# A change to a kernel

A Trainium2 kernel in raw Bass. Each change is traced through the code before it is run; then its result is given, and at the end why.

## The inputs

From the reference program:

~~~python
kernel_name = 'mk_prb_d1_jaxref_r4_5f0852'
~~~

The reference program's inputs, by name, type and shape:

~~~text
L0_attn_x: float32 [4, 512, 1024]
L0_attn_Wq: float32 [1024, 1024]
L0_attn_bq: float32 [1024]
L0_attn_Wk: float32 [1024, 1024]
L0_attn_bk: float32 [1024]
L0_attn_Wv: float32 [1024, 1024]
L0_attn_bv: float32 [1024]
L0_attn_Wo: float32 [1024, 1024]
L0_attn_bo: float32 [1024]
L0_ffn_gate_q: int32 [3584, 1024]
L0_ffn_gate_s: float32 [3584, 8]
L0_ffn_up_q: int32 [3584, 1024]
L0_ffn_up_s: float32 [3584, 8]
L0_ffn_down_q: int32 [1024, 3584]
L0_ffn_down_s: float32 [1024, 28]
~~~

## The kernel

This version passes the check below. Parts that the changes do not touch are left out, as marked.

~~~python
from contextlib import ExitStack
import numpy as np
import concourse.bass as bass
from concourse import mybir
F32 = mybir.dt.float32
F16 = mybir.dt.float16
I32 = mybir.dt.int32
ALU = mybir.AluOpType
ACT = mybir.ActivationFunctionType
AX_X = mybir.AxisListType.X
P = 128
HI, LO = 0, 1
BANK = 512
def build(nc, x_in, Wq, bq, Wk, bk, Wv, bv, Wo, bo, gate_q, gate_s, up_q, up_s, down_q, down_s, out):
    B, S, H = x_in.shape
    T = B * S
    KT = H // P
    DH = 32
    NH = H // DH
    TG = P // DH
    GROUPS = P // TG
    INTER = gate_q.shape[0]
    NI = INTER // P
    TT = T // P
    HALF = T // 2
    CHUNK = T // 4
    CT = CHUNK // P
    EPS = 1e-5
    THRESH = 0.001
    INV_SQRT_D = float(np.float32(1.0 / np.sqrt(DH)))
    W_SCALE = 64.0
    W_UNSCALE = 1.0 / W_SCALE
# ... lines 33 to 35 left out
    ctx_dram = nc.dram_tensor("ctx_scratch", [TT, P, TG, 2, KT, GROUPS], F16).ap()
    xt_dram = nc.dram_tensor("xt_scratch", [TT, P, 2, KT, P], F16).ap()
    with ExitStack() as whole:
        def sem(name):
            return whole.enter_context(nc.semaphore(name))
        def sb(stack, name, shape, dt):
            return stack.enter_context(nc.sbuf_tensor(name, shape, dt))
        ident32 = sb(whole, "ident32", [P, P], F32)
        ident16 = sb(whole, "ident16", [P, P], F16)
        bias_o = sb(whole, "bias_o", [P, KT], F32)
        psum = whole.enter_context(nc.psum_tensor("banks", [P, 8, BANK], F32))
        with ExitStack() as st:
# ... lines 48 to 53 left out
            stats = sb(st, "stats", [P, 2, 6], F32)
            ln_small = sb(st, "ln_small", [P, 8], F32)
            sums = sb(st, "sums", [P, 3, GROUPS], F32)
            with ExitStack() as s1:
                w_rows = sb(s1, "w_rows", [P, 4, H], F32)
# ... lines 59 to 66 left out
        LOWER = 74 * 1024
        lower = sb(whole, "lower", [P, LOWER // 4], F32)
        acc = sb(whole, "acc", [P, 2, KT, HALF], F32)
        xt = sb(whole, "xt", [P, TT, 2, KT, P], F16)
        gate_scale = sb(whole, "gate_scale", [P, NI, KT], F32)
        up_scale = sb(whole, "up_scale", [P, NI, KT], F32)
        down_scale = sb(whole, "down_scale", [P, KT, NI], F32)
        def carve(*wanted):
            at, views = 0, []
            for shape, dt in wanted:
                n = int(np.prod(shape))
                words = n // 2 if dt == F16 else n
                view = lower[:, at:at + words]
# ... lines 80 to 94 left out
        const_mem = sem("const_mem")
        const_ready = sem("const_ready")
        w_loaded = [sem(f"w_loaded{k}") for k in range(4)]
        w_turned = sem("w_turned")
        w_hi = sem("w_hi")
        w_lo = sem("w_lo")
        bias_loaded = sem("bias_loaded")
        bias_turned = sem("bias_turned")
        x_loaded = sem("x_loaded")
        ln_stats = sem("ln_stats")
        ln_mv = sem("ln_mv")
        ln_var = sem("ln_var")
        ln_std = sem("ln_std")
        ln_rstd = sem("ln_rstd")
        xn_ready = sem("xn_ready")
        x_turned = sem("x_turned")
        x_hi = sem("x_hi")
        x_lo = sem("x_lo")
        xt_stored = sem("xt_stored")
        unit_done = sem("unit_done")
        unit_copied = sem("unit_copied")
        unit_hi = sem("unit_hi")
        unit_lo = sem("unit_lo")
        k_turned = sem("k_turned")
        p_turned = [sem(f"p_turned{k}") for k in range(4)]
        batch_done = sem("batch_done")
        batch_out = [sem("batch_out_act"), sem("batch_out_dve")]
        s_done = sem("s_done")
        s_out = sem("s_out")
        row_max = sem("row_max")
        shifted = sem("shifted")
        exp_done = sem("exp_done")
        mask_done = sem("mask_done")
        sum_done = sem("sum_done")
        recip_done = sem("recip_done")
        norm_done = sem("norm_done")
        p_hi = sem("p_hi")
        p_lo = sem("p_lo")
        pv_done = sem("pv_done")
        ctx_hi = sem("ctx_hi")
        ctx_lo = sem("ctx_lo")
        ctx_stored = sem("ctx_stored")
        scales_loaded = sem("scales_loaded")
        xt_loaded = sem("xt_loaded")
        wo_loaded = [sem(f"wo_loaded{k}") for k in range(2)]
        wo_turned = sem("wo_turned")
        wo_hi = sem("wo_hi")
        wo_lo = sem("wo_lo")
        ctx_loaded = [sem(f"ctx_loaded{k}") for k in range(2)]
        proj_done = sem("proj_done")
        proj_out = sem("proj_out")
        q_loaded = [sem(f"q_loaded{k}") for k in range(3)]
        q_conv = [sem(f"q_conv{k}") for k in range(3)]
        q_ready = [sem(f"q_ready{k}") for k in range(3)]
        gu_done = sem("gu_done")
        gu_first = sem("gu_first")
        gu_added = sem("gu_added")
        silu_done = sem("silu_done")
        h_done = sem("h_done")
        h_hi = sem("h_hi")
        h_lo = sem("h_lo")
        down_done = sem("down_done")
        down_copied = sem("down_copied")
        down_added = sem("down_added")
        tail_done = sem("tail_done")
        tail_added = sem("tail_added")
        res_loaded = [sem(f"res_loaded{k}") for k in range(4)]
        y_stored = sem("y_stored")
        anchors = sem("anchors")
        def anchor(eng):
            eng.sem_inc(anchors, 1)
        block = whole.enter_context(nc.Block())
        GATE, UP, DOWN = 0, 1, 2
        Q, K, V = 0, 1, 2
        STEPS = [["S0"], ["S1"], ["S2"], ["S3"], ["X"], ["T4"], ["T5"], [], [], ["T6"], ["T7"], [], ["R0"], ["R1"],
                 ["R2"], ["R3"], ["V0"], ["V1"], [], ["V2"], ["V3"], [], [], []]
        QUARTERS = len(STEPS)
        STATS_AT, ROOT_AT, NORM_AT, SHIFT_AT, EXP_AT, MASK_AT, DIVIDE_AT, P_AT = 0, 2, 2, 3, 5, 7, 7, 8
        LAST_UNITS = (QUARTERS - 2) // 2
        def walk(eng, first, body):
            first()
            body(1)
            with eng.Fori(2, TT - 1) as i:
                body(i)
            body(TT - 1)
            body(TT)
        NEXT_NORM = 18
        def opening(weights, first_x, quarter, next_norm, next_x):
            first_x()
            for w in range(4):
                weights(w)
            for w in range(4, 3 * KT):
                weights(w)
                quarter(w - 4)
                if w == NEXT_NORM:
                    next_norm()
                if w == NEXT_NORM + 2:
                    next_x()
            for s in range(3 * KT - 4, 3 * KT):
                quarter(s)
        def steps_of(i, s):
            for name in STEPS[s]:
                kind, n = name[0], int(name[1:] or 0)
                if kind == "X":
                    if not isinstance(i, int) or i + 1 < TT:
                        yield kind, n
                elif kind == "R":
                    if projects(i):
                        yield kind, n
                else:
                    yield kind, n
        def wo_half(part, n2):
            n, k = n2 // 2, 4 * (n2 % 2)
            return wo_t[:, part, k:k + 4, n * P:(n + 1) * P]
        def wo_bank():
            return psum[:, 1, :].rearrange("p (k r) -> p k r", r=P)
        def output_bank(n):
            return n % 2 if n > KT else 0
        def projects(i):
            return not (isinstance(i, int) and i == TT)
        def wait_pos(eng, s, value):
            if not isinstance(value, int) or value > 0:
                eng.wait_ge(s, value)
        BATCH_BANK = 2
        def pair(n):
            return psum[:, 4 + 2 * n:6 + 2 * n, :].rearrange("p b c -> p (b c)")
        def rows_landed(w):
            return 16 * (w // 4 + 1) + 48 * max(0, w // 4 + 1 - 2 * KT // 4)
        def weight_pair(w):
            n = (4, 6, 2)[w % 3]
            return psum[:, n:n + 2, :].rearrange("p b c -> p (b c)")
        def batch_bank(m):
            return psum[:, BATCH_BANK + m % 2, :].bitcast(F16)
        def s_pair(k):
            return k % 2
        def v_pair(k):
            return (k + 1) % 2
        def block_of(k, r):
            src = pair(v_pair(k)).rearrange("p (g r a b) -> p r b a g", r=TG, a=KT, b=TG)
            return src[r * DH:(r + 1) * DH, r, :, :, :]
        def context_block(k, r, part):
            return ctx_parts[r * DH:(r + 1) * DH, :, part, :, 8 * k:8 * k + 8]
        def unit_view(u):
            return unit32[:, u % 2, :].rearrange("p (h d) -> p h d", d=DH)
        def stack_view(u, part):
            mat, x0 = u // 2, (u % 2) * (NH // 2)
            places = ((0, 1) if part == HI else (2, 3)) if mat == 0 else ((0, 2) if part == HI else (1, 3))
            return [stacks[:, mat, x0:x0 + NH // 2, n * DH:(n + 1) * DH] for n in places]
        k_turns = turned[:, K, :].rearrange("p (x t) -> p x t", t=P)
        def batch_matrix(m):
            return Q if m < 4 else V
        def batch_dest(eng, j, m):
            if batch_matrix(m) == Q:
                wait_pos(eng, s_done, j * 4)
            else:
                wait_pos(eng, pv_done, j * 4)
            return turned[:, batch_matrix(m), :].rearrange("p (t x) -> p t x", x=NH)\
                [:, :, 8 * (m % 4):8 * (m % 4) + 8]
        def batch_source(m):
            return batch_bank(m).rearrange("p (x t) -> p t x", t=P)
        FIRST_DOWN = 16
        EARLY = 16 - FIRST_DOWN // 2
        def downs(t, idx):
            if idx % 2:
                return
            if idx >= FIRST_DOWN and has_prev(t):
                yield 1, (idx - FIRST_DOWN) // 2
            if idx < FIRST_DOWN and not (isinstance(t, int) and t < 2):
                yield 2, EARLY + idx // 2
        def by_dve(d):
            return d % 4 == 0
        def slow_rank(d):
            return d - d // 4 - 1
        SLOTS = []
# ... lines 269 to 272 left out
        GU_SLOT = {unit: n for n, (kind, unit) in enumerate(SLOTS) if kind == "gu"}
        DOWN_SLOT = {unit: n for n, (kind, unit) in enumerate(SLOTS) if kind == "down"}
        def in_use(t, slot):
            kind, unit = SLOTS[slot]
            return kind == "gu" or not isinstance(t, int) or t >= 2 or (t == 1 and unit >= FIRST_DOWN)
        def is_first(slot):
            kind, unit = SLOTS[slot]
            return kind == "gu" and unit // 2 % 8 == 0
        def units_made(t, slot):
            before = (0, 32)[t] if isinstance(t, int) and t < 2 else 36 * t - 6
            return before + sum(in_use(t, n) for n in range(slot + 1))
        def adds_made(t, slot):
            before = (0, 28)[t] if isinstance(t, int) and t < 2 else 32 * t - 6
            return before + sum(in_use(t, n) and not is_first(n) for n in range(slot + 1))
        def has_prev(t):
            return not (isinstance(t, int) and t == 0)
        def has_next(t):
            return not (isinstance(t, int) and t == NI - 1)
        OUT = -1
        LEAD = 11
        TAIL = [(NI - 2, d) for d in range(EARLY, 16)] + [(NI - 1, d) for d in range(LEAD)]
        for d in range(LEAD, 16):
            TAIL += [(OUT, d - LEAD), (NI - 1, d)]
        TAIL += [(OUT, u) for u in range(16 - LEAD, TT)]
        def by_pool(item):
            return item[1] % 3 == 1 if item[0] == OUT else item[1] in (1, 3, 6, 9, 11, 14)
        TAIL_FROM = 12 * (NI - 2) + 6
        TAIL_POOL = [item for item in TAIL if by_pool(item)]
        TAIL_FAST = [item for item in TAIL if not by_pool(item)]
        def made_by(items, half):
            return 1 + max(n for n, (t, d) in enumerate(items) if t == NI - 1 and d // 8 == half)
        CONV_DOWN, CONV_GATE, CONV_UP = 7, 21, 27
        HI_AT0, HI_AT1 = 3, 13
        POOL_AT = {0: ("h", 0), 4: ("l", 0), 10: ("h", 1), 18: ("l", 1)}
        def gu_pair(n):
            return psum[:, 2 * n:2 * n + 2, :].rearrange("p b c -> p (b c)")
        def turned_weights(mat, t):
            if mat == DOWN:
                return down_t[:, :, :, :].rearrange("p a k o -> p (a k o)")[:, bass.ds((t % 2) * KT * P, KT * P)]
            return gu_t[:, mat, :, :].rearrange("p k o -> p (k o)")
        h_flat = h_parts.rearrange("p a b c d -> p (a b c d)")
        def h_part(t, half, part):
            return h_flat[:, bass.ds((t % 2) * (4 * HALF) + (half * 2 + part) * HALF, HALF)]
        def tiles(eng, body):
            body(0)
            body(1)
            with eng.Fori(2, NI - 1) as t:
                body(t)
            body(NI - 1)
        @block.tensor
        def _(pe):
            mm, turn = nc.tensor.matmul, nc.tensor.transpose
            pe.wait_ge(const_ready, 2)
            def weights(w):
                pe.wait_ge(w_loaded[w % 4], rows_landed(w))
                wait_pos(pe, w_hi, w - 2)
                wait_pos(pe, w_lo, w - 2)
                for k in range(KT):
                    last = turn(weight_pair(w)[:, k * P:(k + 1) * P], w_rows[:, w % 4, k * P:(k + 1) * P],
                                ident32[:])
                last.then_inc(w_turned, 1)
            def project(i, s):
# ... lines 335 to 347 left out
            def batch(j, m):
                mat = batch_matrix(m)
                if m % 4 == 0:
                    pe.wait_ge(unit_lo, j * 6 + (2 * mat + 2))
                wait_pos(pe, batch_out[m % 2], j * 4 + m // 2)
                for n in range(8):
                    last = turn(batch_bank(m)[:, n * P:(n + 1) * P], stacks[:, mat, 8 * (m % 4) + n, :], ident16[:])
                last.then_inc(batch_done, 1)
# ... lines 356 to 381 left out
            def first_quarter(s):
                pe.wait_ge(w_hi, 4 * (s // 4) + 4)
                pe.wait_ge(w_lo, 4 * (s // 4) + 4)
                project(0, s)
            def turn_wo(n2):
                n, half = n2 // 2, n2 % 2
                pe.wait_ge(wo_loaded[n % 2], 16 * (n // 2 + 1))
                if n2 == 0:
                    pe.wait_ge(unit_copied, TT * 6)
                else:
                    pe.wait_ge(wo_hi, n2)
                    pe.wait_ge(wo_lo, n2)
                for k in range(4):
                    last = turn(psum[:, 1, k * P:(k + 1) * P],
                                wo_rows[:, n % 2, (4 * half + k) * P:(4 * half + k + 1) * P], ident32[:])
                last.then_inc(wo_turned, 1)
            def output_unit(n, ks):
# ... lines 399 to 432 left out
            def first_tile():
                opening(weights, lambda: None, first_quarter, lambda: None, lambda: None)
                for m in range(4):
                    batch(0, m)
# ... lines 437 to 439 left out
            def pair_free(t, slot):
                tile_of, before = (t, slot - 3) if slot >= 3 else (t - 1, slot + 33)
                if slot < 3 and not has_prev(t):
                    return
                if not in_use(tile_of, before):
                    before -= 3
                if is_first(before):
                    unit = SLOTS[before][1]
                    pe.wait_ge(gu_first, tile_of * 4 + (2 * (unit // 16) + unit % 2 + 1))
                else:
                    pe.wait_ge(gu_added, adds_made(tile_of, before))
            def gate_up(t, idx):
                mat, g, half = idx // 16, idx // 2 % 8, idx % 2
                slot = GU_SLOT[idx]
                if idx in (0, 16):
                    pe.wait_ge(q_ready[mat], 16 * t + 16)
                pair_free(t, slot)
                for c in range(2):
                    for part in (HI, LO):
                        last = mm(psum[:, 2 * (slot % 3) + c, :], gu_t[:, mat, g, :],
                                  xt[:, (2 * half + c) * CT:(2 * half + c + 1) * CT, part, g, :],
                                  start=(part == HI), stop=(part == LO))
                last.then_inc(gu_done, 1)
            def down_fast(t, back, idx, d):
                slot = DOWN_SLOT[idx]
                down_operands(t - back, d)
                pair_free(t, slot)
                down_half(2 * (slot % 3), t - back, d, 0)
                down_half(2 * (slot % 3) + 1, t - back, d, 1).then_inc(gu_done, 1)
            def down_operands(t, d):
                if d == 0:
                    pe.wait_ge(q_ready[DOWN], 16 * t + 16)
                if d % 8 == 0:
                    pe.wait_ge(h_lo, t * 2 + (d // 8 + 1))
            def down_half(bank, t, d, c):
                half, ho = d // 8, d % 8
                weights = down_t[:, :, :, :].rearrange("p a k o -> p (a k o)")
                for part in (HI, LO):
                    at = (t % 2) * (4 * HALF) + ((half * 2 + part) * HALF + c * BANK)
                    last = mm(psum[:, bank, :], weights[:, bass.ds((t % 2) * (KT * P) + ho * P, P)],
                              h_flat[:, bass.ds(at, BANK)], start=(part == HI), stop=(part == LO))
                return last
            def down(t, d, n):
                down_operands(t, d)
                for c in range(2):
                    wait_pos(pe, down_copied, 2 * n + (c - 1))
                    down_half(6 + c, t, d, c).then_inc(down_done, 1)
            pe.wait_ge(proj_out, 4 * KT)
            pe.wait_ge(ctx_lo, TT * 4)
            pe.wait_ge(xt_loaded, 4 * 16)
            def tile(t):
                for idx in range(32):
                    gate_up(t, idx)
                    for back, d in downs(t, idx):
                        if by_dve(d):
                            down_fast(t, back, idx, d)
                        else:
                            down(t - back, d, 12 * (t - back) + slow_rank(d))
            tiles(pe, tile)
            pe.wait_ge(q_ready[DOWN], 16 * NI)
            fast = slow = 0
            def turn_out(u, pair_at, done, halves):
                for k in range(KT):
                    last = turn(psum[:, pair_at + k // 4, (k % 4) * P:(k % 4 + 1) * P],
                                acc[:, u // 8, k, (u % 8) * P:(u % 8 + 1) * P], ident32[:])
                    if k == KT - 1 or (halves and k == KT // 2 - 1):
                        last.then_inc(done, 1)
            for t, d in TAIL:
                pool_n = TAIL_FROM + slow
                if t == OUT and d % 8 == 0:
                    pe.wait_ge(down_added, 2 + TAIL_FROM + made_by(TAIL_POOL, d // 8))
                    pe.wait_ge(tail_added, made_by(TAIL_FAST, d // 8))
                if by_pool((t, d)):
                    if t == OUT:
                        pe.wait_ge(down_copied, 2 * pool_n)
                        turn_out(d, 6, down_done, True)
                    else:
                        down(t, d, pool_n)
                    slow += 1
                else:
                    if fast < 3:
                        pe.wait_ge(gu_added, adds_made(NI - 1, 33 + fast))
                    else:
                        pe.wait_ge(tail_added, fast - 2)
                    if t == OUT:
                        turn_out(d, 2 * (fast % 3), tail_done, False)
                    else:
                        down_operands(t, d)
                        down_half(2 * (fast % 3), t, d, 0)
                        down_half(2 * (fast % 3) + 1, t, d, 1).then_inc(tail_done, 1)
                    fast += 1
        @block.scalar
        def _(act):
            run = nc.scalar.activation
            def weights(w):
                act.wait_ge(w_turned, w + 1)
                run(wt[:, w // KT, HI, :, (w % KT) * P:(w % KT + 1) * P],
                    weight_pair(w).rearrange("p (k r) -> p k r", r=P), ACT.Copy,
                    scale=W_SCALE).then_inc(w_hi, 1)
            def root(i):
                act.wait_ge(ln_var, i + 1)
                run(ln_small[:, 3:4], ln_small[:, 2:3], ACT.Sqrt).then_inc(ln_std, 1)
            def x_part(i):
                act.wait_ge(xn_ready, i + 1)
                wait_pos(act, x_turned, i * 16)
                run(x_parts[:, HI, :], x_tile[:], ACT.Copy).then_inc(x_hi, 1)
            def unit_part(i, u):
                act.wait_ge(unit_copied, i * 6 + (u + 1))
                if u // 2 == K:
                    wait_pos(act, k_turned, i * 16)
                elif not isinstance(i, int) or i:
                    act.wait_ge(batch_done, i * 8 + (2 * (u // 2) - 4))
                dst, src = stack_view(u, HI), unit_view(u)
                for n in range(2):
                    last = run(dst[n], src, ACT.Copy)
                last.then_inc(unit_hi, 1)
            def batch_copy(j, m):
                act.wait_ge(batch_done, j * 8 + (m + 1))
                dst = batch_dest(act, j, m)
                run(dst, batch_source(m), ACT.Copy).then_inc(batch_out[0], 1)
            def scores_out(j, k):
                act.wait_ge(s_done, j * 4 + (k + 1))
                if k == 0:
                    wait_pos(act, mask_done, j)
                src = pair(s_pair(k)).rearrange("p (g h r) -> p g r h", r=TG, h=NH)
                for r in range(TG):
                    last = run(s_c[r * DH:(r + 1) * DH, 8 * k:8 * k + 8, :],
                               src[r * DH:(r + 1) * DH, :, r, :], ACT.Copy, scale=INV_SQRT_D)
                last.then_inc(s_out, 1)
            def exponentials(j):
                act.wait_ge(shifted, j + 1)
                run(p_c[:], p_c[:], ACT.Exp).then_inc(exp_done, 1)
            def prob_hi(j, q):
                if q == 0:
                    act.wait_ge(norm_done, j + 1)
                wait_pos(act, p_turned[q], j * 16)
                for n in range(2):
                    last = run(p_stack[:, 8 * q:8 * q + 8, n, :], p_c[:, 8 * q:8 * q + 8, :], ACT.Copy)
                last.then_inc(p_hi, 1)
            def head_products_hi(j, k):
                act.wait_ge(pv_done, j * 4 + (k + 1))
                if k == 0:
                    wait_pos(act, ctx_stored, j * 64)
                for r in range(TG):
                    last = run(context_block(k, r, HI), block_of(k, r), ACT.Copy)
                last.then_inc(ctx_hi, 1)
            def wo_part(n2):
                act.wait_ge(wo_turned, n2 + 1)
                if n2 == 0:
                    act.wait_ge(unit_done, 6 * TT)
                run(wo_half(HI, n2), wo_bank(), ACT.Copy, scale=W_SCALE).then_inc(wo_hi, 1)
            def output_out(n):
                c, ho = n // KT, n % KT
                act.wait_ge(proj_done, n + 1)
                run(acc[:, c // 2, ho, (c % 2) * CHUNK:(c % 2 + 1) * CHUNK]
                    .rearrange("p (t g r) -> p t g r", g=GROUPS, r=TG),
                    psum[:, output_bank(n), :].rearrange("p (t r g) -> p t g r", r=TG, g=GROUPS), ACT.Identity,
                    bias=bias_o[:, ho:ho + 1], scale=W_UNSCALE).then_inc(proj_out, 1)
            def tile_2(i):
                for s in range(QUARTERS):
                    if not projects(i):
                        if s < 2 * KT:
                            wo_part(s)
                        if s > 2 and s % 2:
                            output_out(s // 2 - 1)
                    for kind, n in steps_of(i, s):
                        if kind == "X":
                            x_part(i + 1)
                        elif kind == "R" and n % 2 == 0:
                            batch_copy(i, n)
                        elif kind == "T" and n % 2 == 0:
                            batch_copy(i - 1, n)
                        elif kind == "S":
                            scores_out(i - 1, n)
                        elif kind == "V":
                            head_products_hi(i - 1, n)
                    if s == ROOT_AT and (not isinstance(i, int) or i + 1 < TT):
                        root(i + 1)
                    if s == EXP_AT:
                        exponentials(i - 1)
                    if s == P_AT:
                        for q in range(4):
                            prob_hi(i - 1, q)
                    if s % 4 == 3 and projects(i):
                        unit_part(i, s // 4)
            root(0)
            def first_quarter(s):
                if s % 4 == 0 and s:
                    unit_part(0, s // 4 - 1)
                if s == QUARTERS - 1:
                    unit_part(0, 5)
            def first_tile():
                opening(weights, lambda: x_part(0), first_quarter, lambda: root(1), lambda: x_part(1))
                batch_copy(0, 0)
                batch_copy(0, 2)
            walk(act, first_tile, tile_2)
            def conv(mat, t):
                act.wait_ge(q_loaded[mat], t * 16 + 16)
                wait_pos(act, q_ready[mat], 16 * t)
                run(q_16[:, mat, :], q_raw[:, mat, :], ACT.Copy).then_inc(q_conv[mat], 1)
            act.wait_ge(xt_stored, 16 * TT)
            act.wait_ge(ctx_lo, TT * 4)
            for n in range(LAST_UNITS, 4 * KT):
                if n == 4 * KT - 4:
                    conv(GATE, 0)
                    conv(UP, 0)
                output_out(n)
            act.wait_ge(scales_loaded, 3 * 16)
            def first_group(t, mat, half):
                acc_of, scale = (g_acc, gate_scale) if mat == GATE else (u_acc, up_scale)
                act.wait_ge(gu_done, units_made(t, GU_SLOT[16 * mat + half]))
                if mat == UP:
                    wait_pos(act, h_done, t * 2 + (half - 1))
                else:
                    wait_pos(act, silu_done, t * 2 + (half - 1))
                anchor(act)
                run(acc_of[:, half, :], gu_pair(GU_SLOT[16 * mat + half] % 3), ACT.Copy,
                    scale=scale[:, :, :].rearrange("p t k -> p (t k)")[:, bass.ds(t * KT, 1)]).then_inc(gu_first, 1)
            def silu(t, half):
                act.wait_ge(gu_added, adds_made(t, GU_SLOT[14 + half]))
                wait_pos(act, h_lo, t * 2 + (half - 1))
                wait_pos(act, h_hi, t * 2 + (half - 1))
                run(h_sb[:, half, :], g_acc[:, half, :], ACT.Silu).then_inc(silu_done, 1)
            def hidden_hi(t, half):
                act.wait_ge(h_done, t * 2 + (half + 1))
                run(h_part(t, half, HI), h_sb[:, half, :], ACT.Copy).then_inc(h_hi, 1)
            def down_copy(t, d, n):
                scale = 1.0
                if not (isinstance(t, int) and t == OUT):
                    scale = down_scale[:, :, :].rearrange("p h t -> p (h t)")[:, bass.ds(t + (d % 8) * NI, 1)]
                act.wait_ge(down_added, n + 1)
                buffer = (n if isinstance(n, int) else slow_rank(d)) % 2
                for c in range(2):
                    act.wait_ge(down_done, 2 * n + (c + 1))
                    anchor(act)
                    run(down_tmp[:, buffer, c * BANK:(c + 1) * BANK], psum[:, 6 + c, :], ACT.Copy, scale=scale)\
                        .then_inc(down_copied, 1)
            def tile(t):
                for idx in range(32):
                    if idx in (0, 1, 16, 17):
                        first_group(t, idx // 16, idx % 2)
                    for back, d in downs(t, idx):
                        if not by_dve(d):
                            down_copy(t - back, d, 12 * (t - back) + slow_rank(d))
                    if idx == CONV_DOWN and has_prev(t):
                        conv(DOWN, t - 1)
                    if idx in (HI_AT0, HI_AT1) and has_prev(t):
                        hidden_hi(t - 1, int(idx == HI_AT1))
                    if idx in (19, 23):
                        silu(t, (idx - 19) // 4)
                    if idx == CONV_GATE and has_next(t):
                        conv(GATE, t + 1)
                    if idx == CONV_UP and has_next(t):
                        conv(UP, t + 1)
            tiles(act, tile)
            conv(DOWN, NI - 1)
# ... lines 696 to 700 left out
        def _(dve):
            v = nc.vector
            def layer_stats(i):
                dve.wait_ge(x_loaded, i * 16 + 16)
                for c in range(2):
                    v.bn_stats(stats[:, c, :], x_tile[:, c * 512:(c + 1) * 512]).then_inc(ln_stats, 1)
                dve.wait_ge(ln_stats, i * 2 + 2)
                anchor(dve)
                v.bn_aggr(ln_small[:, 0:2], stats[:, :, :]).then_inc(ln_mv, 1)
                dve.wait_ge(ln_mv, i + 1)
                v.tensor_scalar(ln_small[:, 2:3], ln_small[:, 1:2], EPS, None, ALU.add).then_inc(ln_var, 1)
            def layer_norm(i):
                dve.wait_ge(ln_std, i + 1)
                v.reciprocal(ln_small[:, 4:5], ln_small[:, 3:4]).then_inc(ln_rstd, 1)
                dve.wait_ge(ln_rstd, i + 1)
                v.tensor_scalar(x_tile[:], x_tile[:], ln_small[:, 0:1], ln_small[:, 4:5],
                                ALU.subtract, ALU.mult).then_inc(xn_ready, 1)
            def x_part(i):
                dve.wait_ge(x_hi, i + 1)
                v.tensor_tensor(x_parts[:, LO, :], x_tile[:], x_parts[:, HI, :], ALU.subtract).then_inc(x_lo, 1)
            def weights(w):
                at = slice((w % KT) * P, (w % KT + 1) * P)
                dve.wait_ge(w_hi, w + 1)
                v.scalar_tensor_tensor(out=wt[:, w // KT, LO, :, at],
                                       in0=weight_pair(w).rearrange("p (k r) -> p k r", r=P), scalar=W_SCALE,
                                       in1=wt[:, w // KT, HI, :, at], op0=ALU.mult,
                                       op1=ALU.subtract).then_inc(w_lo, 1)
            def unit_copy(i, u):
                dve.wait_ge(unit_done, i * 6 + (u + 1))
                wait_pos(dve, unit_lo, i * 6 + (u - 1))
                v.scalar_tensor_tensor(out=unit32[:, u % 2, :], in0=psum[:, u % 2, :], scalar=W_UNSCALE,
                                       in1=bias_qkv[:, u // 2, (u % 2) * BANK:(u % 2 + 1) * BANK],
                                       op0=ALU.mult, op1=ALU.add).then_inc(unit_copied, 1)
            def batch_copy(j, m):
                dve.wait_ge(batch_done, j * 8 + (m + 1))
                dst = batch_dest(dve, j, m)
                v.tensor_copy(dst, batch_source(m)).then_inc(batch_out[1], 1)
            def over_heads(ap):
                return ap.rearrange("p (g a) -> p g a", a=1).broadcast_to((P, GROUPS, DH))
            def softmax_shift(j):
                dve.wait_ge(s_out, j * 4 + 4)
                v.tensor_reduce(sums[:, 0, :], s_c[:], AX_X, ALU.max).then_inc(row_max, 1)
                dve.wait_ge(row_max, j + 1)
                wait_pos(dve, p_lo, j * 4)
                v.tensor_tensor(p_c[:], s_c[:], over_heads(sums[:, 0, :]), ALU.subtract).then_inc(shifted, 1)
            def softmax_mask(j):
                dve.wait_ge(exp_done, j + 1)
                v.scalar_tensor_tensor(out=p_c[:], in0=s_c[:], scalar=THRESH, in1=p_c[:],
                                       op0=ALU.is_gt, op1=ALU.mult).then_inc(mask_done, 1)
                dve.wait_ge(mask_done, j + 1)
                v.tensor_reduce(sums[:, 1, :], p_c[:], AX_X, ALU.add).then_inc(sum_done, 1)
            def softmax_divide(j):
                dve.wait_ge(sum_done, j + 1)
                v.reciprocal(sums[:, 2, :], sums[:, 1, :]).then_inc(recip_done, 1)
                dve.wait_ge(recip_done, j + 1)
                v.tensor_tensor(p_c[:], p_c[:], over_heads(sums[:, 2, :]), ALU.mult).then_inc(norm_done, 1)
            def head_products_lo(j, k):
                dve.wait_ge(ctx_hi, j * 4 + (k + 1))
                for r in range(TG):
                    last = v.tensor_tensor(context_block(k, r, LO), block_of(k, r), context_block(k, r, HI),
                                           ALU.subtract)
                last.then_inc(ctx_lo, 1)
            def wo_part(n2):
                dve.wait_ge(wo_hi, n2 + 1)
                v.scalar_tensor_tensor(out=wo_half(LO, n2), in0=wo_bank(), scalar=W_SCALE, in1=wo_half(HI, n2),
                                       op0=ALU.mult, op1=ALU.subtract).then_inc(wo_lo, 1)
            def tile_2(i):
                more = not isinstance(i, int) or i + 1 < TT
                for s in range(QUARTERS):
                    if s % 4 == 3 and projects(i):
                        unit_copy(i, s // 4)
                    if not projects(i) and s < 2 * KT:
                        wo_part(s)
                    for kind, n in steps_of(i, s):
# ... lines 775 to 780 left out
                        elif kind == "V":
                            head_products_lo(i - 1, n)
                    if s == STATS_AT and more:
                        layer_stats(i + 1)
                    if s == NORM_AT and more:
                        layer_norm(i + 1)
                    if s == SHIFT_AT:
                        softmax_shift(i - 1)
                    if s == MASK_AT:
                        softmax_mask(i - 1)
                    if s == DIVIDE_AT:
                        softmax_divide(i - 1)
            layer_stats(0)
            layer_norm(0)
            def first_quarter(s):
                if s == 4:
                    dve.wait_ge(bias_loaded, 4 * 16)
                    dve.wait_ge(bias_turned, 1)
                if s % 4 == 0 and s:
                    unit_copy(0, s // 4 - 1)
                if s == QUARTERS - 1:
                    unit_copy(0, 5)
            def next_norm():
                layer_stats(1)
                layer_norm(1)
            def first_tile():
                opening(weights, lambda: x_part(0), first_quarter, next_norm, lambda: x_part(1))
                batch_copy(0, 1)
                batch_copy(0, 3)
            walk(dve, first_tile, tile_2)
            dve.wait_ge(scales_loaded, 3 * 16)
            def add_group(t, idx):
                mat, g, half = idx // 16, idx // 2 % 8, idx % 2
                acc_of, scale = (g_acc, gate_scale) if mat == GATE else (u_acc, up_scale)
                slot = GU_SLOT[idx]
                dve.wait_ge(gu_done, units_made(t, slot))
# ... lines 817 to 820 left out
                v.scalar_tensor_tensor(
                    out=acc_of[:, half, :], in0=gu_pair(slot % 3),
                    scalar=scale[:, :, :].rearrange("p t k -> p (t k)")[:, bass.ds(t * KT + g, 1)],
                    in1=acc_of[:, half, :], op0=ALU.mult, op1=ALU.add).then_inc(gu_added, 1)
            def hidden(t, half):
                dve.wait_ge(silu_done, t * 2 + (half + 1))
                dve.wait_ge(gu_added, adds_made(t, GU_SLOT[30 + half]))
                v.tensor_tensor(h_sb[:, half, :], h_sb[:, half, :], u_acc[:, half, :], ALU.mult).then_inc(h_done, 1)
            def hidden_lo(t, half):
                dve.wait_ge(h_hi, t * 2 + (half + 1))
                v.tensor_tensor(h_part(t, half, LO), h_sb[:, half, :], h_part(t, half, HI), ALU.subtract)\
                    .then_inc(h_lo, 1)
            def add_fast(t, back, idx, d):
                slot, half, ho = DOWN_SLOT[idx], d // 8, d % 8
                dve.wait_ge(gu_done, units_made(t, slot))
                if not isinstance(t, int) or t - back > 0:
                    dve.wait_ge(gu_added, adds_made(t - 1, slot))
                v.scalar_tensor_tensor(
                    out=acc[:, half, ho, :], in0=gu_pair(slot % 3),
                    scalar=down_scale[:, :, :].rearrange("p h t -> p (h t)")[:, bass.ds(t + (ho * NI - back), 1)],
                    in1=acc[:, half, ho, :], op0=ALU.mult, op1=ALU.add).then_inc(gu_added, 1)
            def tile(t):
                for idx in range(32):
                    if idx // 2 % 8:
                        add_group(t, idx)
                    for back, d in downs(t, idx):
                        if by_dve(d):
                            add_fast(t, back, idx, d)
# ... lines 849 to 867 left out
        def _(pool):
            g = nc.gpsimd
            g.memset(ident32[:], 0.0).then_inc(const_mem, 1)
            g.memset(ident16[:], 0.0).then_inc(const_mem, 1)
            pool.wait_ge(const_mem, 2)
            for m in (ident32, ident16):
                g.affine_select(out=m[:], in_=m[:], compare_op=ALU.not_equal, fill=1.0, base=0,
                                pattern=[[-1, P]], channel_multiplier=1).then_inc(const_ready, 1)
            pool.wait_ge(bias_loaded, 4 * 16)
            g.tensor_copy(bias_qkv[:, 2, :].rearrange("p (d h) -> p d h", h=NH),
                          unit32[:, :, :].rearrange("p a n -> p (a n)").rearrange("p (h d) -> p d h", d=DH))\
                .then_inc(bias_turned, 1)
            def lo_part(dst, src, hi):
                return g.tensor_tensor(dst, src, hi, ALU.subtract)
            def unit_part(i, u):
                pool.wait_ge(unit_hi, i * 6 + (u + 1))
                src, hi = unit_view(u), stack_view(u, HI)
                for n in range(2):
                    last = lo_part(stack_view(u, LO)[n], src, hi[n])
                last.then_inc(unit_lo, 1)
            def prob_lo(j, q):
                pool.wait_ge(p_hi, j * 4 + (q + 1))
                at = slice(8 * q, 8 * q + 8)
                for n in range(2):
                    last = lo_part(p_stack[:, at, 2 + n, :], p_c[:, at, :], p_stack[:, at, n, :])
                last.then_inc(p_lo, 1)
            def tile_2(i):
                for s in range(QUARTERS):
                    if s == P_AT:
                        for q in range(4):
                            prob_lo(i - 1, q)
                    if s % 4 == 3 and projects(i):
                        unit_part(i, s // 4)
            def first_units():
                for u in range(6):
                    unit_part(0, u)
            walk(pool, first_units, tile_2)
            pool.sem_inc(down_added, 2)
            def add_down(at, half, ho):
                pool.wait_ge(down_copied, at * 2 + 2)
                pool.wait_ge(down_added, at + 1)
                buffer = (at if isinstance(at, int) else slow_rank(8 * half + ho)) % 2
                g.tensor_tensor(acc[:, half, ho, :], acc[:, half, ho, :], down_tmp[:, buffer, :],
                                ALU.add).then_inc(down_added, 1)
            def hidden(t, half):
                pool.wait_ge(silu_done, t * 2 + (half + 1))
                pool.wait_ge(gu_added, adds_made(t, GU_SLOT[30 + half]))
                g.tensor_tensor(h_sb[:, half, :], h_sb[:, half, :], u_acc[:, half, :], ALU.mult).then_inc(h_done, 1)
            def hidden_lo(t, half):
                pool.wait_ge(h_hi, t * 2 + (half + 1))
                g.tensor_tensor(h_part(t, half, LO), h_sb[:, half, :], h_part(t, half, HI), ALU.subtract)\
                    .then_inc(h_lo, 1)
            def tile(t):
                for idx in range(32):
                    for back, d in downs(t, idx):
                        if not by_dve(d):
                            add_down(12 * (t - back) + slow_rank(d), d // 8, d % 8)
                    if idx in POOL_AT and has_prev(t):
                        kind, half = POOL_AT[idx]
                        if kind == "h":
                            hidden(t - 1, half)
                        else:
                            hidden_lo(t - 1, half)
# ... lines 931 to 941 left out
        def _(sp):
            sp.dma_start(x_tile[:], x_rows[0:P, :]).then_inc(x_loaded, 16)
            def load_w(w):
                if w >= 4:
                    sp.wait_ge(w_turned, w - 3)
                if w < 2 * KT:
                    sp.dma_start(w_rows[:, w % 4, :], (Wq, Wk)[w // KT][(w % KT) * P:(w % KT + 1) * P, :])\
                        .then_inc(w_loaded[w % 4], 16)
                else:
                    by_dim = Wv.rearrange("(h d) k -> d h k", d=DH)
                    for n in range(TG):
                        sp.dma_start(w_rows[n * NH:(n + 1) * NH, w % 4, :], by_dim[(w % KT) * TG + n, :, :])\
                            .then_inc(w_loaded[w % 4], 16)
            def load_x(i):
                sp.wait_ge(x_lo, i)
                sp.dma_start(x_tile[:], x_rows[bass.ds(i * P, P), :]).then_inc(x_loaded, 16)
            def xt_slot(i):
                return xt_tile[:, :, :].rearrange("p a b -> p (a b)")[:, bass.ds((i % 2) * (2 * KT * P), 2 * KT * P)]
            def turn_x(i):
                sp.wait_ge(x_lo, i + 1)
                anchor(sp)
                if not isinstance(i, int) or i > 1:
                    sp.wait_ge(xt_stored, i * 16 - 16)
                    anchor(sp)
                    sp.wait_ge(unit_done, i * 6 - 6)
                    anchor(sp)
                sp.dma_start_transpose(xt_slot(i).rearrange("p (n t) -> p n t", t=P),
                                       x_parts[:, :, :].rearrange("p a b -> p (a b)")).then_inc(x_turned, 16)
            def store_xt(i):
                sp.wait_ge(x_turned, i * 16 + 16)
                anchor(sp)
                src = xt_slot(i)
                sp.dma_start(xt_dram.rearrange("t p a k c -> t p (a k c)")[bass.ds(i, 1), :, :]
                             .rearrange("t p c -> (t p) c"), src).then_inc(xt_stored, 16)
            for w in range(4):
                load_w(w)
            turn_x(0)
            for w in range(4, 8):
                load_w(w)
            for dst, b in ((bias_qkv[:, 0, :], bq), (bias_qkv[:, 1, :], bk),
                           (unit32[:, :, :].rearrange("p a n -> p (a n)"), bv)):
                sp.dma_start(dst, b.rearrange("(a n) -> a n", a=1).broadcast_to((P, H))).then_inc(bias_loaded, 16)
            sp.dma_start(bias_o[:], bo.rearrange("(g p) -> p g", p=P),
                         allow_slow_non_contiguous=True).then_inc(bias_loaded, 16)
            load_x(1)
            for w in range(8, 3 * KT):
                load_w(w)
                if w == 12:
                    store_xt(0)
            def store_context(j):
                sp.wait_ge(ctx_lo, j * 4 + 4)
                anchor(sp)
                tile = ctx_dram.rearrange("t p r a k g -> t p (r a k g)")[bass.ds(j, 1), :, :]\
                    .rearrange("t (b d) (r c) -> (t d) b r c", d=DH, r=TG)
                for r in range(TG):
                    sp.dma_start(tile[:, :, r, :], ctx_parts[r * DH:(r + 1) * DH, :, :, :, :]
                                 .rearrange("p b a k g -> p b (a k g)")).then_inc(ctx_stored, 16)
            def turn_k(i):
                if isinstance(i, int) and i == 0:
                    sp.wait_ge(w_turned, 3 * KT)
                sp.wait_ge(unit_lo, i * 6 + (2 * K + 2))
                anchor(sp)
                wait_pos(sp, s_done, i * 4)
                anchor(sp)
                sp.dma_start_transpose(k_turns, stacks[:, K, :, :].rearrange("p x c -> p (x c)"))\
                    .then_inc(k_turned, 16)
            def turn_probs(j, q):
                sp.wait_ge(p_lo, j * 4 + (q + 1))
                if q == 0:
                    anchor(sp)
                    wait_pos(sp, pv_done, j * 4)
                anchor(sp)
                at = slice(8 * q, 8 * q + 8)
                sp.dma_start_transpose(probs_t[:, :].rearrange("p (g c) -> p g c", c=P)[:, at, :],
                                       p_stack[:, at, :, :].rearrange("p g n h -> p (g n h)"))\
                    .then_inc(p_turned[q], 16)
            def load_context(c):
                sp.dma_start(ctx_t[c % 2].rearrange("p (t r) a k g -> p t (r a k g)", r=TG),
                             ctx_dram[c * CT:(c + 1) * CT].rearrange("t p r a k g -> p t (r a k g)"))\
                    .then_inc(ctx_loaded[c % 2], 16)
            def load_wo(n):
                if n >= 2:
                    sp.wait_ge(wo_turned, 2 * (n - 1))
                sp.dma_start(wo_rows[:, n % 2, :], Wo[n * P:(n + 1) * P, :]).then_inc(wo_loaded[n % 2], 16)
            def tile_2(i):
                if not isinstance(i, int) or i + 1 < TT:
                    load_x(i + 1)
                if not isinstance(i, int) or i > 1:
                    store_context(i - 2)
                if not isinstance(i, int) or i + 1 < TT:
                    turn_x(i + 1)
                if not projects(i):
                    for n in range(2, KT):
                        load_wo(n)
                for q in range(4):
                    turn_probs(i - 1, q)
                if not isinstance(i, int) or i + 1 < TT:
                    store_xt(i + 1)
                if projects(i):
                    turn_k(i)
                if not projects(i):
                    sp.wait_ge(unit_done, 6 * TT)
                    load_context(1)
                if isinstance(i, int) and i == TT - 1:
                    sp.wait_ge(unit_done, 6 * (TT - 1) + 2)
                    load_wo(0)
                    load_wo(1)
                    sp.wait_ge(ctx_stored, 64 * 2 * CT)
                    load_context(0)
            def first_tile():
                turn_x(1)
                turn_k(0)
                store_xt(1)
            walk(sp, first_tile, tile_2)
            store_context(TT - 1)
            sp.wait_ge(ctx_stored, 64 * TT)
            sp.wait_ge(xt_stored, 16 * TT)
            sp.wait_ge(pv_done, 4 * TT)
            for dst, s_in in ((gate_scale, gate_s), (up_scale, up_s)):
                sp.dma_start(dst[:], s_in.rearrange("(t p) g -> p t g", p=P)).then_inc(scales_loaded, 16)
            sp.dma_start(down_scale[:], down_s.rearrange("(h p) t -> p h t", p=P)).then_inc(scales_loaded, 16)
            for c in range(4):
                if c < 2:
                    sp.wait_ge(proj_done, KT * (c + 1))
                    load_context(c + 2)
                sp.dma_start(xt[:, c * CT:(c + 1) * CT, :, :, :].rearrange("p t a k c -> p t (a k c)"),
                             xt_dram[c * CT:(c + 1) * CT].rearrange("t p a k c -> p t (a k c)"))\
                    .then_inc(xt_loaded, 16)
            sp.wait_ge(proj_done, 3 * KT)
            def load_q(mat, t):
                wait_pos(sp, q_conv[mat], t)
                anchor(sp)
                if mat == DOWN:
                    sp.dma_start(q_raw[:, DOWN, :].rearrange("p (h i) -> p h i", i=P),
                                 down_q[:, bass.ds(t * P, P)].rearrange("(h p) i -> p h i", p=P))\
                        .then_inc(q_loaded[mat], 16)
                else:
                    src = gate_q if mat == GATE else up_q
                    sp.dma_start(q_raw[:, mat, :], src[bass.ds(t * P, P), :]).then_inc(q_loaded[mat], 16)
            def turn_q(mat, t):
                sp.wait_ge(q_conv[mat], t + 1)
                anchor(sp)
                if mat == GATE and has_prev(t):
                    sp.wait_ge(gu_done, units_made(t - 1, GU_SLOT[15]))
                if mat == UP and has_prev(t):
                    sp.wait_ge(gu_done, units_made(t - 1, GU_SLOT[31]))
                if mat == DOWN and not (isinstance(t, int) and t < 2):
                    sp.wait_ge(down_done, t * 24 - 24)
                    anchor(sp)
                    sp.wait_ge(gu_done, units_made(t, DOWN_SLOT[8]))
                anchor(sp)
                sp.dma_start_transpose(turned_weights(mat, t).rearrange("p (k o) -> p k o", o=P),
                                       q_16[:, mat, :]).then_inc(q_ready[mat], 16)
            for mat in (GATE, UP, DOWN):
                load_q(mat, 0)
            turn_q(GATE, 0)
            turn_q(UP, 0)
            def tile(t):
                load_q(GATE, t + 1)
                load_q(UP, t + 1)
                if has_prev(t):
                    turn_q(DOWN, t - 1)
                    load_q(DOWN, t)
                turn_q(GATE, t + 1)
                turn_q(UP, t + 1)
            tile(0)
            tile(1)
            with sp.Fori(2, NI - 1) as t:
# ... lines 1110 to 1114 left out
            for c in range(4):
                sp.dma_start(x_res[:, 4 * c:4 * c + 4, :],
                             x_rows[4 * c * P:4 * (c + 1) * P, :].rearrange("(t p) h -> p t h", p=P))\
                    .then_inc(res_loaded[c], 16)
            for u in range(TT):
                if by_pool((OUT, u)):
                    sp.wait_ge(down_added, 2 + TAIL_FROM + TAIL_POOL.index((OUT, u)) + 1)
                else:
                    sp.wait_ge(tail_added, TAIL_FAST.index((OUT, u)) + 1)
                sp.dma_start(out_rows[u * P:(u + 1) * P, :], x_res[:, u, :]).then_inc(y_stored, 16)
            sp.wait_ge(y_stored, 16 * TT)
_INS = ["L0_attn_x", "L0_attn_Wq", "L0_attn_bq", "L0_attn_Wk", "L0_attn_bk", "L0_attn_Wv", "L0_attn_bv",
        "L0_attn_Wo", "L0_attn_bo", "L0_ffn_gate_q", "L0_ffn_gate_s", "L0_ffn_up_q", "L0_ffn_up_s",
        "L0_ffn_down_q", "L0_ffn_down_s"]
_OUTS = [((4, 512, 1024), "float32")]
def kernel(**inputs):
# ... lines 1131 to 1136 left out
    for name in _INS:
        a = _np.ascontiguousarray(inputs[name])
        arrays[f"in_{name}_dram"] = a
        args.append(nc.dram_tensor(f"in_{name}_dram", a.shape, _mybir.dt.from_np(a.dtype), kind="ExternalInput").ap())
    for i, (shape, dtype) in enumerate(_OUTS):
        dt = _mybir.dt.from_np(_np.dtype(dtype))
        args.append(nc.dram_tensor(f"out_{i}_dram", shape, dt, kind="ExternalOutput").ap())
# ... lines 1144 to 1148 left out
~~~

## The check

Each version is built for the chip and then run in the instruction-level simulator with its race detector on. The run must end, and the outputs must be finite and agree with the reference within bounds. A version can fail by a data race, a semaphore race, a deadlock, NaN or inf, wrong values, a read of memory that it has not written, or a refusal by the build. The simulator fills memory that was never written with NaN and refuses most reads of bytes that still belong to an earlier tile.

## Change 1, to the kernel above

~~~diff
--- before.py
+++ after.py
@@ -166,10 +166,10 @@
         block = whole.enter_context(nc.Block())
         GATE, UP, DOWN = 0, 1, 2
         Q, K, V = 0, 1, 2
-        STEPS = [["S0"], ["S1"], ["S2"], ["S3"], ["X"], ["T4"], ["T5"], [], [], ["T6"], ["T7"], [], ["R0"], ["R1"],
+        STEPS = [["S0"], ["S1"], ["S2"], ["S3"], [], ["T4"], ["T5"], [], [], ["T6"], ["T7"], ["X"], ["R0"], ["R1"],
                  ["R2"], ["R3"], ["V0"], ["V1"], [], ["V2"], ["V3"], [], [], []]
         QUARTERS = len(STEPS)
-        STATS_AT, ROOT_AT, NORM_AT, SHIFT_AT, EXP_AT, MASK_AT, DIVIDE_AT, P_AT = 0, 2, 2, 3, 5, 7, 7, 8
+        STATS_AT, ROOT_AT, NORM_AT, SHIFT_AT, EXP_AT, MASK_AT, DIVIDE_AT, P_AT = 8, 9, 10, 3, 5, 7, 7, 8
         LAST_UNITS = (QUARTERS - 2) // 2
         def walk(eng, first, body):
             first()
@@ -539,6 +539,7 @@
             def root(i):
                 act.wait_ge(ln_var, i + 1)
                 run(ln_small[:, 3:4], ln_small[:, 2:3], ACT.Sqrt).then_inc(ln_std, 1)
+                run(ln_small[:, 5:6], ident32[:, 0:1], ACT.Exp, scale=0.0)
             def x_part(i):
                 act.wait_ge(xn_ready, i + 1)
                 wait_pos(act, x_turned, i * 16)
@@ -622,6 +623,7 @@
                             prob_hi(i - 1, q)
                     if s % 4 == 3 and projects(i):
                         unit_part(i, s // 4)
+            act.wait_ge(const_ready, 2)
             root(0)
             def first_quarter(s):
                 if s % 4 == 0 and s:
@@ -1028,14 +1030,13 @@
                     load_x(i + 1)
                 if not isinstance(i, int) or i > 1:
                     store_context(i - 2)
-                if not isinstance(i, int) or i + 1 < TT:
-                    turn_x(i + 1)
                 if not projects(i):
                     for n in range(2, KT):
                         load_wo(n)
                 for q in range(4):
                     turn_probs(i - 1, q)
                 if not isinstance(i, int) or i + 1 < TT:
+                    turn_x(i + 1)
                     store_xt(i + 1)
                 if projects(i):
                     turn_k(i)
~~~

### Trace

1. Hunks in order.
   - `STEPS`: "X" moves from quarter 4 to quarter 11; `QUARTERS` stays 24.
   - Constants: stats 0→8, root 2→9, norm 2→10. These touch `x_tile`, `ln_small`, `stats`, `x_parts`.
   - `root`: adds an Exp from `ident32[:, 0:1]` to `ln_small[:, 5:6]`, with no increment.
   - ScalarE start: `act.wait_ge(const_ready, 2)`.
   - SP `tile_2`: `turn_x(i + 1)` moves behind the four `turn_probs(i - 1, q)`, just before `store_xt(i + 1)`.

2. Order of the norm chain in tile i. VectorE at quarter 8 runs `layer_stats(i + 1)`, giving `ln_var` = i+2. ScalarE at quarter 9 runs `root(i + 1)`, which waits for i+2. VectorE at 10 runs `layer_norm`, which waits `ln_std` i+2 and gives `xn_ready` i+2. ScalarE at 11 runs `x_part(i + 1)`. Producers come first in every pair. VectorE's "X" branch lies in the left-out part of `tile_2`; `steps_of` drives it.

3. Is `x_tile` loaded and free? `load_x(i + 1)` waits `x_lo >= i+1`, met by the X step of tile i-1. At i=2 that is `x_lo` 3, from quarter 11 of tile 1. `layer_stats` waits `x_loaded` 16(i+2). ScalarE's read of `x_tile` precedes `x_hi`, which precedes `x_lo`, so the next load cannot overtake it.

4. Is `x_parts` free at quarter 11? `x_part(i+1)` waits `x_turned >= 16(i+1)`, which is `turn_x(i)`, issued in SP's tile i-1. For i=1 it is `turn_x(1)` from `first_tile`, bringing 32. The overwrite is held until the transpose has landed.

5. Can SP deadlock? In tile i it issues `load_x(i+1)`, `store_context(i-2)`, the four `turn_probs`, and then waits `x_lo >= i+2`. That needs VectorE through quarter 11.
   - `turn_probs(i-1, q)` needs `p_lo` 4(i-1)+q+1. It comes from `prob_lo` at quarter 8, after `prob_hi`, which needs `norm_done` (quarter 7) and `p_turned[q]` 16(i-1), issued in the SP tile before. None needs X of tile i.
   - Quarter 11 on VectorE starts with `unit_copy(i, 2)`: `unit_done` 6i+3 and `unit_lo` 6i+1. GpSimd's `unit_part(i, 0)` supplies the latter from quarter 3.
   - ScalarE runs X before `unit_part(i, 2)`, whose `k_turned` 16i comes from `turn_k(i-1)` in the previous SP tile.

   So SP's wait has no printed path back to an instruction behind it.

6. Who consumes what SP now issues late? `x_turned` for i+1 feeds `store_xt(i+1)` and the next tile's projection (`project` is partly left out). `turn_k(i)` waits `unit_lo` 6i+4, and `k_turned` 16(i+1) is first needed for scores of tile i in iteration i+1. The context store that ScalarE's V0 waits on, `ctx_stored` 64(i-1), is `store_context(i-2)`, still ahead of the stall.

7. Did `turn_probs` lean on waits inside `turn_x`? Those were `x_lo` i+2, `xt_stored` 16i and `unit_done` 6i. `turn_probs` reads `p_stack` (`p_lo`) and overwrites `probs_t` (`pv_done` 4(i-1)); both waits are its own. The `xt_slot` waits moved with `turn_x`: slot (i+1)%2 was last used by tile i-1, covered by 16i and 6i.

8. Are two transposing streams created? The Trainium skill says transposes on different streams corrupt each other, but ones issued from SP form one stream. All remain on `sp`.

9. The added Exp: who wrote `ident32`? GpSimd memset, then `affine_select`, each select adding 1 to `const_ready`; the value 2 means both. GpSimd's constants wait for nothing from ScalarE, so the new wait ends. Afterwards `ident32` is only read. The input is 0 or 1 times 0.0, so exp gives 1, finite.

10. Does column 5 collide? Columns 0:2, 2, 3 and 4 are in use; 5 is not seen elsewhere. Sqrt writes 3 and Exp does not read it. For successive Exps, the skill calls ScalarE's queue strict FIFO, and the chain `x_hi` → `x_lo` → `x_loaded` → `ln_var` also stands between Exp(i) and root(i+1). Same operand kinds as the other ScalarE calls, in SBUF.

11. Memory reuse when `st` is reused by `lower`, `acc`, `xt`: the last Exp is in iteration TT-2=14, before `x_part(15)` on ScalarE. `turn_x(15)` waits `x_lo` 16, and `load_wo(0)` comes only in iteration 15. Later SP loads over those bytes stay ordered, whatever the unseen `carve` places there.

12. End trips: at i=15 `i + 1 < TT` is false, so X, stats, root, norm and `turn_x` are all skipped; at 16 likewise. Counts match on all engines. The opening uses `NEXT_NORM`, untouched.

13. Weighing: no fault found. The riskiest new access is the delayed transpose of `x_parts` against the next overwrite, closed by `wait_pos(act, x_turned, i * 16)`. The forecast is a pass; doubt rests on left-out lines of `project` and VectorE's `tile_2`.

Verdict before the run: it passes the check (chance of passing: 87 in 100).

### Result

The version passed the check. It also gave the right result on a Trainium2 chip.

## Why change 1 passed

A near version read memory that it had not written, or went out of bounds:

~~~text
RuntimeError: Attempt to read data for sbuf tensor sums (id: 17) accessed memory that's uninitialized
~~~

From that version to this one:

~~~diff
--- before.py
+++ after.py
@@ -540,5 +540,5 @@
                 act.wait_ge(ln_var, i + 1)
                 run(ln_small[:, 3:4], ln_small[:, 2:3], ACT.Sqrt).then_inc(ln_std, 1)
-                run(ln_small[:, 5:6], sums[:, 0, 0:1], ACT.Exp, scale=0.0)
+                run(ln_small[:, 5:6], ident32[:, 0:1], ACT.Exp, scale=0.0)
             def x_part(i):
                 act.wait_ge(xn_ready, i + 1)
@@ -624,4 +624,5 @@
                     if s % 4 == 3 and projects(i):
                         unit_part(i, s // 4)
+            act.wait_ge(const_ready, 2)
             root(0)
             def first_quarter(s):
~~~

The easiest place to break was the added Exp in `root`. It runs for the first time in `root(0)`, before `walk`, when few buffers hold data, and even with `scale=0.0` the instruction reads its input.

The near version read `sums[:, 0, 0:1]`. The first printed write of `sums` is `tensor_reduce(sums[:, 0, :], ...)` in `softmax_shift(j)`, which first runs with j = 0 in tile 1. Both `root(0)` and `root(1)` come earlier, hence the message that `sums` is uninitialized. The message names only the tensor; the reader is pinned by the differing lines.

This version reads `ident32[:, 0:1]`. GpSimd fills it with `memset`, then `affine_select`, and the two selects raise `const_ready` to 2. `act.wait_ge(const_ready, 2)` ahead of `root(0)` orders the read after both. `ident32` is not rewritten in the printed code. The result goes to `ln_small[:, 5:6]`, a column with no printed reader.

The moved schedule holds too. Statistics, root, norm and X keep their order at quarters 8, 9, 10 and 11. `turn_x(i + 1)` moved with its own waits, and `wait_pos(act, x_turned, i * 16)` keeps `x_parts` from being overwritten before the transpose has landed. The deciding rule, that every byte an activation like this one reads must have been written, comes from the check and its message.

The trace in hindsight. Step 9 decided it, by asking who wrote `ident32` before `root(0)`; steps 4, 5 and 7 closed the moved transpose. The recounted values agree: `x_turned` 32 at i = 1, `unit_done` 6i+3 and `unit_lo` 6i+1 for `unit_copy(i, 2)`, and 16i with 6i for the waits inside `turn_x(i + 1)`. Steps 2, 6 and 11 rested partly on left-out lines: VectorE's X branch, `project` with the scores, and `carve`. The pass settles that, on the input run, these gave no race, deadlock or wrong value, and the chip result was right as well. Step 13 ranked the transpose above the new read, though the near run failed at the read.

To carry over. When a dummy activation is added only for its side effect, find who wrote its input before the first call, even with a scale of 0.0, and check that a wait orders that write first.
